# A change to a kernel

A Trainium2 kernel in raw Bass. Each change is traced through the code before it is run; then its result is given, and at the end why.

## The inputs

The reference program's inputs, by name, type and shape:

~~~text
L0_attn_hidden_states: float32 [2, 1024, 512]
L0_attn_Wq: float32 [4096, 512]
L0_attn_Wk: float32 [1024, 512]
L0_attn_Wv: float32 [1024, 512]
L0_attn_Wo: float32 [512, 4096]
L0_ffn_Wq: float32 [64, 512]
L0_ffn_Wr: float32 [48, 64]
L0_ffn_aux_keys: float32 [128, 64]
L0_ffn_aux_values: float32 [128, 512]
L0_ffn_Wvd: float32 [32, 512]
L0_ffn_Wvu: float32 [512, 32]
L0_ffn_Wu1: float32 [128, 512]
L0_ffn_bu1: float32 [128]
L0_ffn_Wu2: float32 [1, 128]
L0_ffn_bu2: float32 [1]
L0_ffn_gate_w1: float32 []
L0_ffn_gate_bias: float32 []
L0_ffn_log_rel: float32 [128]
L1_attn_Wq: float32 [512, 512]
L1_attn_Wk: float32 [512, 128]
L1_attn_Wv: float32 [512, 128]
L1_attn_Wo: float32 [512, 512]
L1_ffn_W: float32 [512, 512]
L1_ffn_bias: float32 [512]
L1_ffn_A: float32 [16, 16, 512]
L1_ffn_Bf: float32 [16, 512, 16]
L1_ffn_coeffs: float32 [16]
L1_ffn_scales: float32 [16]
~~~

## The kernel

This version passes the check below. Parts that the changes do not touch are left out, as marked.

~~~python
from contextlib import ExitStack
import numpy as np
import concourse.bass as bass
from concourse import mybir
F = mybir.dt.float32
R = mybir.dt.float32r
BF = mybir.dt.bfloat16
ALU = mybir.AluOpType
ACT = mybir.ActivationFunctionType
AX = mybir.AxisListType
P = 128
B, S, E = 2, 1024, 512
NT = S // P
EC = E // P
H0, KV0, D0 = 32, 8, 128
GQ = H0 // KV0
KV1, D1 = 8, 16
# ... lines 18 to 26 left out
ST1 = 4 * D1 + 2
ONE = 1
V1W = 32
def build(nc, a, out):
    ctx = ExitStack()
    with ctx:
        def sbuf(stack, name, shape, dt=F):
            return stack.enter_context(nc.sbuf_tensor(name, shape, dt))
        def sem(name):
            return ctx.enter_context(nc.semaphore(name))
        ident = sbuf(ctx, "ident", [P, P])
        ident_r = sbuf(ctx, "ident_r", [P, P], R)
        ident_b = sbuf(ctx, "ident_b", [P, P], BF)
        mask_ge = sbuf(ctx, "mask_ge", [P, P], BF)
        mask_le = sbuf(ctx, "mask_le", [P, P], BF)
# ... lines 42 to 55 left out
        psum = ctx.enter_context(nc.psum_tensor("psum", [P, 8, 512], F))
# ... lines 57 to 94 left out
        with phb:
# ... lines 96 to 110 left out
            k_f = sbuf(phb, "k_f", [P, S])
            w_st = sbuf(phb, "w_st", [P, 2, 512])
            wq_hi = sbuf(phb, "wq_hi", [P, 2, 512], R)
            wq_lo = sbuf(phb, "wq_lo", [P, 2, 512], R)
            wk_hi = sbuf(phb, "wk_hi", [P, 512], R)
            wk_lo = sbuf(phb, "wk_lo", [P, 512], R)
            wv_hi = sbuf(phb, "wv_hi", [P, 512], R)
            wv_lo = sbuf(phb, "wv_lo", [P, 512], R)
            wo_hi = sbuf(phb, "wo_hi", [P, 2, 512], R)
            wo_lo = sbuf(phb, "wo_lo", [P, 2, 512], R)
            stat = sbuf(phb, "stat", [P, 3, 4])
        phd = ExitStack()
        with phd:
            q1 = sbuf(phd, "q1", [P, NT, E])
            k1 = sbuf(phd, "k1", [P, NT, KV1 * D1])
            v1 = sbuf(phd, "v1", [P, NT, KV1, D1 + 1])
            g1 = sbuf(phd, "g1", [P, NT, E])
            bias_b = sbuf(phd, "bias_b", [P, E])
            phc = ExitStack()
            with phc:
                gx = sbuf(phc, "gx", [P, NT, E])
                w1_f = sbuf(phc, "w1_f", [P, EC, W1N + E])
                w1_hi = sbuf(phc, "w1_hi", [P, EC, W1N + E], R)
                w1_lo = sbuf(phc, "w1_lo", [P, EC, W1N + E], R)
                st1 = sbuf(phc, "st1", [P, NT, 6])
                mv1 = sbuf(phc, "mv1", [P, NT, 2])
                rs1 = sbuf(phc, "rs1", [P, NT])
                ra = sbuf(phc, "ra", [P, QK1])
# ... lines 139 to 155 stand in the diff
            "x_loaded", "wa_loaded", "wa_hi_done", "wa_lo_done", "xn_ready", "xT_psum", "xT_hi_done", "xT_lo_done",
            "z_psum", "gelu_in", "gelu_exp", "query_psum", "query_done", "router_psum", "sc_done", "gate_in",
            "gate_exp", "att_in", "att_exp", "att_ready", "eT_psum", "eT_done", "aux_psum", "g0_lin", "g0_exp",
            "g0_ready", "g0_stored",
            "tabs_loaded", "w_loaded0", "w_loaded1", "w_hi_done", "w_ready", "prep_psum", "raw_ready", "swapped", "roped",
            "prep_hi", "prep_done", "v_psum", "v_evac", "scores_ready", "negmax_ready", "exp_done", "recip_ready",
            "ta_full", "tb_full", "ta_evac", "tb_evac", "pv_done", "o_norm", "o_hi_done", "o_lo_done",
# ... lines 163 to 169 stand in the diff
            "sync": ("y_stored0", "y_stored1",),
            "vector": ("y_ready", "xT_lo_done", "tb_evac", "o_norm", "oproj_evac", "qm_max", "pv1_evac", "roped", "qkv_evac", "ffn_lin", "g0_lin",),
            "scalar": ("raw_ready", "exp_done", "ta_evac", "qt_evac", "km_exp", "ctxT_evac", "o_hi_done", "v_evac",),
            "gpsimd": ("w_ready",),
            "tensor": ("pv_done", "scores_ready", "tb_full", "oproj_psum", "qt_psum", "km_psum", "qm_psum", "pv1_psum",),
# ... lines 175 to 178 left out
        def hilo(pe, dst, lhs, rhs, start=True, stop=True):
            (lh, ll), (rh, rl) = lhs, rhs
            pe.matmul(dst, ll, rh, start=start, stop=False)
            pe.matmul(dst, lh, rl, start=False, stop=False)
            return pe.matmul(dst, lh, rh, start=False, stop=stop)
# ... lines 184 to 186 left out
        def w_items(prefetch):
            return [(t, *W_STEP[t]) for t in sorted(W_STEP)
                    if prefetch or t in (1, 5, 7, 9, 30, 31)]
        def w_index(prefetch, kind, j):
            return [x[1:] for x in w_items(prefetch)].index((kind, j)) + 1
        def prep_steps(prefetch):
            own = [(j + 1, 8 * j + 2, 8 * j + 4) for j in range(GQ - 1)]
            return own + ([(4, 24, 25), (5, 27, 28)] if prefetch else [])
# ... lines 195 to 198 left out
        def pv_parts(t):
            c = (t - 6) // 4
            return (c, (t - 6) % 4) if t >= 6 else None
# ... lines 202 to 207 stand in the diff
            give_credit(sp, "sync")
            x_view = a["x"].rearrange("(t p) e -> p t e", p=P)
# ... lines 210 to 217 left out
            for dst, src in pro:
                sp.dma_start(dst, src).then_inc(s["pro_loaded"], 16)
# ... lines 220 to 225 left out
            with sp.Fori(0, B) as b:
# ... lines 227 to 239 left out
                def load_unit(kind, j, g, slot, busy_until):
                    src = w_src[kind]
# ... lines 242 to 244 left out
                    sp.dma_start(w_st[:, slot, :], src[n, :, :]).then_inc(s[f"w_loaded{slot}"], 16)
# ... lines 246 to 270 left out
                sp.dma_start(q1[:], xb).then_inc(s["xx_loaded"], 16)
# ... lines 272 to 274 left out
                sp.wait_ge(s["ffn_done"], NT * (b + 1))
                sp.dma_start(wo1[:], a["wo1"]).then_inc(s["wo1_loaded"], 16)
# ... lines 277 to 284 left out
        def _(pool):
# ... lines 286 to 292 left out
            for m in (ident, ident_b):
                pool.affine_select(out=m[:], in_=m[:], compare_op=ALU.not_equal, fill=1.0, base=0,
                                   pattern=[[-1, P]], channel_multiplier=1)
            pool.affine_select(out=mask_ge[:], in_=mask_ge[:], compare_op=ALU.is_ge, fill=NEG, base=0,
                               pattern=[[1, P]], channel_multiplier=-1)
            pool.affine_select(out=mask_le[:], in_=mask_le[:], compare_op=ALU.is_ge, fill=NEG, base=0,
# ... lines 299 to 306 left out
            with pool.Fori(0, B) as b:
                G0 = b * KV0
                def split_lo(u, kind, j):
# ... lines 310 to 312 left out
                    pool.tensor_tensor(lo, w_st[:, slot, :], hi.bitcast(F), ALU.subtract).then_inc(s["w_ready"], 1)
                for i, (kind, j) in enumerate(W_PRE):
                    split_lo((10 * G0 + i, i), kind, j)
                def group(G, prefetch):
                    for i, (t, kind, j) in enumerate(w_items(prefetch)):
                        split_lo((10 * G + 4 + i, i), kind, j)
                with pool.Fori(0, KV0 - 1) as g:
                    group(G0 + g, True)
# ... lines 321 to 326 stand in the diff
            bank = lambda i: psum[:, i, :]
            pe.wait_ge(s["consts"], 2)
# ... lines 329 to 346 left out
            with pe.Fori(0, B) as b:
                G0 = b * KV0
                pe.wait_ge(s["y_ready"], ONE + NT * b)
                def transposed(t, src, base):
                    pe.wait_ge(s["xn_ready"], base + t + 1)
                    pe.wait_ge(s["xT_lo_done"], ONE + base + max(t - 1, 0))
                    for c in range(EC):
                        last = pe.matmul(bank(t % 2)[:, c * P:(c + 1) * P], src[:, t, c * P:(c + 1) * P], ident[:],
# ... lines 355 to 397 left out
                def group(G, prefetch):
# ... lines 399 to 407 left out
                    def scores(t):
# ... lines 409 to 412 left out
                        sl = 2 * (t % 2)
# ... lines 414 to 416 left out
                        for bi, (lo, n) in enumerate(((0, 512), (512, KEYS - 512))):
                            dst = psum[:, sl + bi, 0:n]
# ... lines 419 to 425 left out
                    def transposes(t):
                        qi = t % NT
                        sl = t % 3
# ... lines 429 to 431 left out
                        for kb in range(NT):
                            if kb == qi:
                                src = stat[:, 2, t % 4:t % 4 + 1].broadcast_to([P, P])
                            else:
                                c = (kb - qi - 1) % NT
                                src = probs[:, sl, c * P:(c + 1) * P]
# ... lines 438 to 442 left out
                    def pv(c, part):
# ... lines 444 to 451 left out
                        for i in (2 * part, 2 * part + 1):
                            kb = pv_keys(c)[i]
# ... lines 454 to 461 left out
                    def oproj(pair, tt, dst):
                        first = 4 * pair + (3 if tt < 4 else 4)
                        if tt % 4 == 0:
                            pe.wait_ge(s["o_lo_done"], CG * G + first)
                            if tt == 0:
                                for i in (0, 1):
                                    pe.wait_ge(s["w_ready"], ONE + wbase + w_index(prefetch, "o", 2 * pair + i))
# ... lines 469 to 472 left out
                    for t in range(TG):
# ... lines 474 to 497 left out
                        if t in preps:
                            pr, half = preps[t]
# ... lines 500 to 523 left out
                for i, p in enumerate(("k", "q")):
                    pe.wait_ge(s["w_ready"], ONE + 10 * G0 + i + 1)
                    for half in range(2):
                        pe.wait_ge(s["raw_ready"], ONE + 10 * G0 + 2 * i + half)
                        prep_lump(None, half, w_slot(p, 0))
                with pe.Fori(0, KV0 - 1) as g:
# ... lines 530 to 532 left out
                for t in range(NT + 1):
                    if t < NT:
                        transposed(t, gx, 2 * NT * b + NT)
                    if t >= 1:
# ... lines 537 to 540 left out
                        if u >= 2:
                            pe.wait_ge(s["qkv_evac"], ONE + NT * b + u - 1)
                            pe.wait_ge(s["ffn_lin"], ONE + NT * b + u - 1)
# ... lines 544 to 546 left out
                                            (w1_hi[:, c, lo:lo + n], w1_lo[:, c, lo:lo + n]), c == 0, c == EC - 1)
                        last.then_inc(s["qkv_psum"], 1)
                        for c in range(EC):
# ... lines 550 to 615 stand in the diff
                    if t < NT:
                        pe.wait_ge(s["ctxT_evac"], ONE + NT * b + max(t - 1, 0))
                        for c in range(EC):
                            last = pe.matmul(psum[:, t % 2, c * P:(c + 1) * P], ctx1[:, t, c * P:(c + 1) * P], ident[:],
                                             start=True, stop=True, is_transpose=True)
                        last.then_inc(s["ctxT_psum"], 1)
                    if t >= 1:
# ... lines 623 to 625 left out
                        for c in range(EC):
                            last = pe.matmul(bank(2 + u % 2), ctxT[:, c, u * P:(u + 1) * P], wo1[:, c, :],
# ... lines 628 to 630 left out
        def _(act):
            give_credit(act, "scalar")
            act.wait_ge(s["consts"], 2)
            act.activation(ident_r[:], ident[:], ACT.Copy)
            act.wait_ge(s["pro_stats"], 3)
            act.activation(pr_sm[:, 7 * B * NT:7 * B * NT + 1], pr_sm[:, 0:1], ACT.Copy).then_inc(s["pro_act"], 1)
            act.activation(pr_sm[:, 7 * B * NT + 1:7 * B * NT + 2], pr_sm[:, 0:1], ACT.Copy).then_inc(s["pro_act"], 1)
# ... lines 638 to 640 left out
            with act.Fori(0, B) as b:
                G0 = b * KV0
                def hi_of(t, base):
                    act.wait_ge(s["xT_psum"], base + t + 1)
                    act.activation(xT_hi[:, :, t * P:(t + 1) * P], psum[:, t % 2, :].rearrange("p (c n) -> p c n", c=EC),
                                   ACT.Copy).then_inc(s["xT_hi_done"], 1)
                act.wait_ge(s["wa_loaded"], 16 * (b + 1))
                act.activation(wa_hi[:], wa_f[:], ACT.Copy).then_inc(s["wa_hi_done"], 1)
# ... lines 649 to 661 left out
                act.activation(sc[:], rep[:], ACT.Exp).then_inc(s["att_exp"], 1)
                act.wait_ge(s["eT_psum"], b + 1)
                act.activation(eT[:].rearrange("p t n -> p (t n)"),
                               psum[:, 2:4, :].rearrange("p a n -> p (a n)"), ACT.Copy).then_inc(s["eT_done"], 1)
# ... lines 666 to 670 left out
                def w_hi(idx, i, kind, j):
                    act.wait_ge(s[f"w_loaded{i % 2}"], 16 * (idx + 1))
                    act.activation(w_slot(kind, j)[0], w_st[:, i % 2, :], ACT.Copy).then_inc(s["w_hi_done"], 1)
                def raw_copy(p, half):
                    act.wait_ge(s["prep_psum"], 2 * p + half + 1)
# ... lines 676 to 679 left out
                def q_hi(p, j, free):
                    act.wait_ge(s["roped"], ONE + p + 1)
                    act.wait_ge(s["scores_ready"], ONE + free)
                    act.activation(qT_hi[:, j % 2, :], q_f[:], ACT.Copy).then_inc(s["prep_hi"], 1)
# ... lines 684 to 689 left out
                def group(G, prefetch):
# ... lines 691 to 709 left out
                    def o_hi(c):
                        j, half = c // 2, c % 2
                        act.wait_ge(s["o_norm"], ONE + CG * G + c + 1)
                        act.wait_ge(s["oproj_psum"], ONE + 2 * NT * G + (0 if j < 2 else 4 + 4 * half))
                        act.activation(oT_hi[:, j % 2, 512 * half:512 * half + 512], o_f[:], ACT.Copy)\
                            .then_inc(s["o_hi_done"], 1)
                    for t in range(TG):
                        exp(t)
                        if t == 1:
                            for half in range(2):
                                act.wait_ge(s["v_psum"], 2 * G + half + 1)
# ... lines 721 to 725 left out
                        if t in raws:
                            pr, half = raws[t]
# ... lines 728 to 750 left out
                    if prefetch:
# ... lines 752 to 756 left out
                for p in range(2):
                    for half in range(2):
                        raw_copy(5 * G0 + p, half)
                k_hi(G0)
                q_hi(5 * G0 + 1, 0, TG * G0)
                with act.Fori(0, KV0 - 1) as g:
# ... lines 763 to 765 left out
                act.activation(w1_hi[:], w1_f[:], ACT.Copy).then_inc(s["w1_hi_done"], 1)
                for t in range(NT + 1):
                    if t < NT:
                        hi_of(t, 2 * NT * b + NT)
                    if t >= 1:
# ... lines 771 to 818 stand in the diff
                                   ACT.Copy).then_inc(s["ctxT_evac"], 1)
        @block.vector
        def _(dve):
            give_credit(dve, "vector")
            N2 = B * NT
            def sm(i, n=N2):
# ... lines 825 to 832 left out
            dve.tensor_scalar(sm(0), mv0[:, :, 1], LN_EPS, None, ALU.add).then_inc(s["pro_stats"], 1)
            dve.memset(sm(6, 2), 0.0)
            dve.wait_ge(s["pro_loaded"], 16 * 16)
            dve.tensor_tensor(pr_mix[:], pr_cs[:, :, 0], pr_cs[:, :, 1], ALU.mult)
            dve.drain()
            for k in range(2):
                last = dve.tensor_scalar(pr_b[:, k, :], pr_b[:, k, :], pr_mix[:, k:k + 1], None, ALU.mult)
                last.then_inc(s["pro_stats"], 1)
            dve.wait_ge(s["pro_pow"], 1)
            dve.tensor_tensor(sm(2), rstd0[:], rstd0[:], ALU.mult)
            dve.drain()
            dve.tensor_tensor(sm(1), sm(2), mv0[:, :, 1], ALU.mult).then_inc(s["pro_stats"], 1)
# ... lines 845 to 864 left out
            with dve.Fori(0, B) as b:
                G0 = b * KV0
                def lo_of(t, base):
                    dve.wait_ge(s["xT_hi_done"], base + t + 1)
                    dve.tensor_tensor(xT_lo[:, :, t * P:(t + 1) * P], psum[:, t % 2, :].rearrange("p (c n) -> p c n", c=EC),
                                      xT_hi[:, :, t * P:(t + 1) * P].bitcast(F), ALU.subtract).then_inc(s["xT_lo_done"], 1)
                dve.wait_ge(s["x_loaded"], 16 * (b + 1))
                dve.wait_ge(s["wa_hi_done"], b + 1)
                dve.tensor_tensor(wa_lo[:], wa_f[:], wa_hi[:].bitcast(F), ALU.subtract).then_inc(s["wa_lo_done"], 1)
# ... lines 874 to 878 left out
                for t in range(NT):
                    dve.tensor_scalar(xn[:, t, :], acc[:, t, :], mean[:, t:t + 1], rstd[:, t:t + 1],
                                      ALU.subtract, ALU.mult).then_inc(s["xn_ready"], 1)
# ... lines 882 to 893 left out
                dve.tensor_tensor(zt[:], zt[:], zb[:], ALU.mult).then_inc(s["gelu_in"], 1)
# ... lines 895 to 908 left out
                dve.tensor_scalar(sig, sig, 0.5, scal_b[:, 0:1], ALU.mult, ALU.add).then_inc(s["gate_in"], 1)
# ... lines 910 to 920 left out
                dve.tensor_scalar(u, u, scal_b[:, 1:2], scal_b[:, 2:3], ALU.mult, ALU.add).then_inc(s["gate_in"], 1)
# ... lines 922 to 948 left out
                dve.tensor_reduce(ssum, sc[:], AX.X, ALU.add).then_inc(s["att_ready"], 1)
# ... lines 950 to 954 left out
                for t in range(NT):
                    dve.wait_ge(s["aux_psum"], NT * b + t + 1)
                    dve.scalar_tensor_tensor(xn[:, t, :], psum[:, 4 + t % 2, :], coef[:, t:t + 1], xn[:, t, :],
                                             ALU.mult, ALU.add).then_inc(s["g0_lin"], 1)
# ... lines 959 to 966 left out
                def rope(p, dst):
# ... lines 968 to 970 left out
                    dve.tensor_tensor(swp[:], swp[:], sinT[:], ALU.mult).then_inc(s["rope_mul"], 1)
                    dve.wait_ge(s["rope_mul"], p + 1)
                    dve.tensor_tensor(dst[:], dst[:], swp[:], ALU.add).then_inc(s["roped"], 1)
# ... lines 974 to 982 left out
                def group(G, prefetch):
# ... lines 984 to 992 left out
                    def recip(t):
                        dve.wait_ge(s["exp_done"], ONE + TG * G + t + 1)
                        dve.reciprocal(stat[:, 2, t % 4:t % 4 + 1], stat[:, 1, t % 4:t % 4 + 1]).then_inc(s["recip_ready"], 1)
# ... lines 996 to 1009 left out
                    def o_lo(c):
                        j, half = c // 2, c % 2
                        dve.wait_ge(s["o_hi_done"], ONE + CG * G + c + 1)
                        sl = (slice(None), j % 2, slice(512 * half, 512 * half + 512))
                        dve.tensor_tensor(oT_lo[sl], o_f[:], oT_hi[sl].bitcast(F), ALU.subtract).then_inc(s["o_lo_done"], 1)
                    def add_out(pair, tt):
                        dve.wait_ge(s["acc_zero"], b + 1)
                        dve.wait_ge(s["oproj_psum"], ONE + 2 * NT * G + NT * pair + tt + 1)
# ... lines 1018 to 1074 left out
                dve.tensor_tensor(w1_lo[:], w1_f[:], w1_hi[:].bitcast(F), ALU.subtract).then_inc(s["w1_lo_done"], 1)
                dve.memset(v1[:, :, :, D1:D1 + 1], 1.0)
                dve.wait_ge(s["x1_rstd"], b + 1)
                def qkv_out(u):
                    dve.wait_ge(s["qkv_psum"], NT * b + u + 1)
                    dve.wait_ge(s["qkv_evac"], ONE + NT * b + u)
                    both = psum[:, 2 + 2 * (u % 2):4 + 2 * (u % 2), :].rearrange("p a n -> p (a n)")
                    nh = QK1 // D1
                    qk = both[:, 0:QK1].rearrange("p (h k d) -> p h k d", k=2, d=D1 // 2)
                    tab = lambda lo, n: cs1[:, u, lo:lo + n].unsqueeze(1).broadcast_to([P, nh, n])
                    rbv = rb[:].rearrange("p (h k d) -> p h k d", k=2, d=D1 // 2)
                    dve.tensor_tensor(ra[:].rearrange("p (h d) -> p h d", d=D1),
                                      both[:, 0:QK1].rearrange("p (h d) -> p h d", d=D1), tab(0, D1), ALU.mult)
                    dve.tensor_tensor(rbv[:, :, 0, :], qk[:, :, 1, :], tab(D1, D1 // 2), ALU.mult)
                    dve.tensor_tensor(rbv[:, :, 1, :], qk[:, :, 0, :], tab(D1 + D1 // 2, D1 // 2), ALU.mult)
                    dve.tensor_copy(v1[:, u, :, 0:D1], both[:, QK1:W1N].rearrange("p (g d) -> p g d", d=D1))
                    dve.drain()
                    dve.tensor_tensor(q1[:, u, :], ra[:, 0:E], rb[:, 0:E], ALU.add)
                    dve.tensor_tensor(k1[:, u, :], ra[:, E:QK1], rb[:, E:QK1], ALU.add).then_inc(s["qkv_evac"], 1)
                    dve.wait_ge(s["ffn_psum"], NT * b + u + 1)
                    dve.tensor_tensor(g_lin[:, u % 2, :], psum[:, 6 + u % 2, :], bias_b[:], ALU.add).then_inc(s["ffn_lin"], 1)
                def silu(u):
                    dve.wait_ge(s["ffn_exp"], NT * b + u + 1)
                    dve.scalar_tensor_tensor(g1[:, u, :], g_exp[:, u % 2, :], 1.0, g_lin[:, u % 2, :],
                                             ALU.add, ALU.mult).then_inc(s["ffn_done"], 1)
                for t in range(NT + 2):
                    if t < NT:
                        dve.tensor_scalar(gx[:, t, :], acc[:, t, :], mv1[:, t, 0:1], rs1[:, t:t + 1],
                                          ALU.subtract, ALU.mult).then_inc(s["xn_ready"], 1)
                        lo_of(t, 2 * NT * b + NT)
                    if 1 <= t <= NT:
                        qkv_out(t - 1)
# ... lines 1107 to 1154 stand in the diff
                        dve.wait_ge(s[f"y_stored{t % 2}"], ONE + 8 * NT * b + 16 * (t // 2))
                    dve.scalar_tensor_tensor(y_sb[:, t % 2, :], psum[:, 2 + t % 2, :], 0.5, g1[:, t, :],
                                             ALU.mult, ALU.mult)
                    dve.drain()
                    dve.tensor_tensor(y_sb[:, t % 2, :], y_sb[:, t % 2, :], acc[:, t, :], ALU.add).then_inc(s["y_ready"], 1)
def tables():
    t = np.arange(S, dtype=np.float32)
# ... lines 1162 to 1166 left out
    inv1 = (np.float32(1.0) / np.float32(500000.0) ** (np.arange(0, D1, 2, dtype=np.float32) / np.float32(D1))).astype(np.float32)
    f1 = (t[:, None] * inv1[None, :]).astype(np.float32).astype(np.float64)
    r1 = float(D1) ** -0.25
    cs1 = np.concatenate([np.cos(f1), np.cos(f1), -np.sin(f1), np.sin(f1)], 1) * r1
    cs1 = cs1.reshape(NT, P, 2 * D1).transpose(1, 0, 2)
    return {k: np.ascontiguousarray(v, dtype=np.float32) for k, v in (("cosT", cosT), ("sinT", sinT), ("cs1", cs1))}
def padded(w, rows, cols):
    o = np.zeros((rows, cols), np.float32)
# ... lines 1175 to 1219 left out
~~~

## The check

Each version is built for the chip and then run in the instruction-level simulator with its race detector on. The run must end, and the outputs must be finite and agree with the reference within bounds. A version can fail by a data race, a semaphore race, a deadlock, NaN or inf, wrong values, a read of memory that it has not written, or a refusal by the build. The simulator fills memory that was never written with NaN and refuses most reads of bytes that still belong to an earlier tile.

## Change 1, to the kernel above

~~~diff
--- before.py
+++ after.py
@@ -139,17 +139,19 @@
                 rb = sbuf(phc, "rb", [P, QK1])
                 g_lin = sbuf(phc, "g_lin", [P, 2, E])
                 g_exp = sbuf(phc, "g_exp", [P, 2, E])
-            q_st = sbuf(phd, "q_st", [P, 2, NT, ST1], R)
+            q_st = sbuf(phd, "q_st", [P, 2, NT, GQ, ST1], R)
             k_st = sbuf(phd, "k_st", [P, NT, ST1], R)
-            kT1 = sbuf(phd, "kT1", [P, S], R)
-            qTa = sbuf(phd, "qTa", [P, S], R)
+            kT1 = sbuf(phd, "kT1", [P, 2, S], R)
+            qTa = sbuf(phd, "qTa", [P, 2, S], R)
             qTb = sbuf(phd, "qTb", [P, 2, S], R)
             nm1 = sbuf(phd, "nm1", [P, 2, NT])
             rc1 = sbuf(phd, "rc1", [P, NT])
-            pT1 = sbuf(phd, "pT1", [P, 2, NT * (NT + 1) // 2, P])
             ctx1 = sbuf(phd, "ctx1", [P, NT, E])
+            wo1 = sbuf(phd, "wo1", [P, EC, E])
+            php = ExitStack()
+            with php:
+                pT1 = sbuf(php, "pT1", [P, 2, NT * (NT + 1) // 2, P])
             ctxT = sbuf(phd, "ctxT", [P, EC, S])
-            wo1 = sbuf(phd, "wo1", [P, EC, E])
             y_sb = sbuf(phd, "y_sb", [P, 2, E])
         s = {n: sem(n) for n in (
             "consts", "pro_loaded", "pro_x", "pro_mm", "pro_evac", "pro_act", "pro_stats", "pro_pow", "pro_weff",
@@ -163,7 +165,7 @@
             "oproj_psum", "oproj_evac", "acc_zero", "pt_zero", "rope_mul",
             "gx_loaded", "x1_ready", "x1_stats", "x1_rstd", "w1_loaded", "w1_hi_done", "w1_lo_done", "qkv_psum",
             "qkv_evac", "ffn_psum", "ffn_lin", "ffn_exp", "ffn_done", "xx_loaded", "x1_mul",
-            "wo1_loaded", "st_hi", "st_ready", "qt_psum", "qt_evac", "kt_evac", "qm_psum", "qm_max", "nm_ready",
+            "wo1_loaded", "st_ready", "qt_psum", "qt_evac", "qm_psum", "qm_max", "nm_ready",
             "km_psum", "km_exp", "pv1_psum", "pv1_evac", "ctxT_psum", "ctxT_evac", "y_psum", "y_ready", "y_stored0", "y_stored1",
         )}
         credited = {
@@ -202,6 +204,16 @@
         def pv_keys(c):
             own = 4 * (c % 2)
             return [(own + 4) % 8 + i for i in range(4)] + [own + i for i in range(4)]
+        PH, XL, XP = 2 * GQ, 8, 4 * 2 * GQ + 4
+        NPAIR = KV1 // 2
+        QCH = NT + NT // 2
+        def x_turns(j, prefetch):
+            return [w for w, there in (("T1", prefetch or j + 2 < PH), ("K", j % GQ == 1 and (prefetch or j < GQ)),
+                                       ("T2", prefetch or j + 1 < PH)) if there]
+        def x_at(j, what, prefetch):
+            return XL + 2 * (sum(len(x_turns(i, prefetch)) for i in range(j)) + x_turns(j, prefetch).index(what))
+        def q_chunks():
+            return [(i, bi, min(512, (i + 1) * P - 512 * bi)) for i in reversed(range(NT)) for bi in range((i + 4) // 4)]
         block = ctx.enter_context(nc.Block())
         @block.sync
         def _(sp):
@@ -321,6 +333,34 @@
                 group(G0 + KV0 - 1, False)
                 pool.wait_ge(s["x1_stats"], b + 1)
                 pool.tensor_tensor(rs1[:], rs1[:], minus_half[:], ALU.pow).then_inc(s["x1_rstd"], 1)
+                pool.wait_ge(s["qkv_evac"], ONE + NT * (b + 1))
+                pool.wait_ge(s["ffn_done"], NT * (b + 1))
+                def stacks(g, par):
+                    k_src = k1[:].rearrange("p t (g d) -> p t g d", d=D1)[:, :, g, :]
+                    q_src = q1[:].rearrange("p t (g j d) -> p t g j d", j=GQ, d=D1)[:, :, g, :, :]
+                    for o in (0, 1):
+                        pool.tensor_copy(k_st[:, :, o * D1:(o + 1) * D1], k_src)
+                    for o in (0, 2):
+                        pool.tensor_copy(q_st[:, par, :, :, o * D1:(o + 1) * D1], q_src)
+                    pool.memset(k_st[:, :, 4 * D1:ST1].bitcast(F), 1.0)
+                    pool.memset(q_st[:, par, :, :, 4 * D1:ST1].bitcast(F), 0.0)
+                    pool.drain()
+                    for o in (2, 3):
+                        last = pool.tensor_tensor(k_st[:, :, o * D1:(o + 1) * D1], k_src, k_st[:, :, 0:D1].bitcast(F),
+                                                  ALU.subtract)
+                    last.then_inc(s["st_ready"], 1)
+                    for o in (1, 3):
+                        last = pool.tensor_tensor(q_st[:, par, :, :, o * D1:(o + 1) * D1], q_src,
+                                                  q_st[:, par, :, :, 0:D1].bitcast(F), ALU.subtract)
+                    last.then_inc(s["st_ready"], 1)
+                for par in range(2):
+                    if par == 1:
+                        pool.wait_ge(s["qt_psum"], ONE + XP * NPAIR * b + 2)
+                    stacks(par, par)
+                with pool.Fori(0, NPAIR - 1) as n:
+                    for par in range(2):
+                        pool.wait_ge(s["qt_psum"], ONE + XP * (NPAIR * b + n) + x_at(GQ * par + 2, "T2", True) + 2)
+                        stacks(2 * n + 2 + par, par)
         @block.tensor
         def _(pe):
             give_credit(pe, "tensor")
@@ -550,66 +590,95 @@
                             last = hilo(pe, bank(6 + u % 2), xT(c, u * P, (u + 1) * P),
                                         (w1_hi[:, c, W1N:], w1_lo[:, c, W1N:]), c == 0, c == EC - 1)
                         last.then_inc(s["ffn_psum"], 1)
-                X, QM, KM, Y = 0, 2, 4, 6
-                def stack_T(src, evac_count):
-                    pe.wait_ge(s["qt_evac"], ONE + evac_count)
-                    for t in range(NT):
-                        last = pe.matmul(psum[0:ST1, X + t // 4, (t % 4) * P:(t % 4 + 1) * P].bitcast(R), src[:, t, :],
+                QM, KM, X, Y = 0, 2, 6, 7
+                def stack_T(src, half, x):
+                    pe.wait_ge(s["qt_evac"], ONE + x)
+                    for i in range(4):
+                        last = pe.matmul(psum[0:ST1, X, i * P:(i + 1) * P].bitcast(R), src[:, 4 * half + i, :],
                                          ident_r[:], start=True, stop=True, is_transpose=True)
                     last.then_inc(s["qt_psum"], 1)
-                with pe.Fori(0, KV1) as g:
-                    G = b * KV1 + g
-                    pe.wait_ge(s["qkv_evac"], ONE + NT * (b + 1))
-                    pe.wait_ge(s["ffn_lin"], ONE + NT * (b + 1))
-                    pe.wait_ge(s["st_ready"], 5 * G + 1)
-                    stack_T(k_st, 8 * G)
-                    for step in range(GQ + 2):
-                        ha, hb, hc = step, step - 1, step - 2
-                        if ha < GQ:
-                            pe.wait_ge(s["st_ready"], 5 * G + 2 + ha)
-                            if ha == 0:
-                                pe.wait_ge(s["kt_evac"], G + 1)
-                            stack_T(q_st[:, ha % 2], 8 * G + 2 * ha)
-                            pe.wait_ge(s["qt_evac"], ONE + 8 * G + 2 * ha + 1)
-                        if 0 <= hb < GQ:
-                            pe.wait_ge(s["qt_evac"], ONE + 8 * G + 2 * hb + 2)
-                        for i in range(NT):
-                            if ha < GQ:
-                                n = (i + 1) * P
-                                pe.wait_ge(s["qm_max"], ONE + NT * (GQ * G + ha) + i)
-                                for bi in range((n + 511) // 512):
-                                    w = min(512, n - 512 * bi)
-                                    diag = 512 * bi + w == n
-                                    last = pe.matmul(psum[:, QM + bi, 0:w], qTa[0:ST1, i * P:(i + 1) * P],
-                                                     kT1[0:ST1, 512 * bi:512 * bi + w], start=True, stop=not diag)
-                                    if diag:
-                                        last = pe.matmul(psum[:, QM + bi, w - P:w], ident_b[:], mask_le[:],
-                                                         start=False, stop=True)
-                                last.then_inc(s["qm_psum"], 1)
-                            if 0 <= hb < GQ:
-                                n = S - i * P
-                                pe.wait_ge(s["km_exp"], ONE + NT * (GQ * G + hb) + i)
-                                for bi in range((n + 511) // 512):
-                                    w = min(512, n - 512 * bi)
-                                    q0 = i * P + 512 * bi
-                                    last = pe.matmul(psum[:, KM + bi, 0:w], kT1[0:ST1, i * P:(i + 1) * P],
-                                                     qTb[0:ST1, hb % 2, q0:q0 + w], start=True, stop=bi > 0)
-                                    if bi == 0:
-                                        last = pe.matmul(psum[:, KM, 0:P], ident_b[:], mask_ge[:], start=False, stop=True)
-                                last.then_inc(s["km_psum"], 1)
-                            if 0 <= hc < GQ:
-                                if i == 0:
-                                    pe.wait_ge(s["km_exp"], ONE + NT * (GQ * G + hc + 1))
-                                    pe.wait_ge(s["pv1_evac"], ONE + GQ * G + hc)
-                                for kb in range(i + 1):
-                                    off = kb * NT - kb * (kb - 1) // 2 + (i - kb)
-                                    last = pe.matmul(psum[:, Y, i * V1W:i * V1W + D1 + 1], pT1[:, hc % 2, off, :],
-                                                     v1[:, kb, g, :], start=(kb == 0), stop=(kb == i))
-                        if 0 <= hc < GQ:
-                            last.then_inc(s["pv1_psum"], 1)
-                        if ha < GQ:
-                            pe.wait_ge(s["nm_ready"], GQ * G + ha + 1)
-                            stack_T(q_st[:, ha % 2], 8 * G + 2 * ha + 1)
+                def q_scores(j, h, c):
+                    i, bi, w = q_chunks()[c]
+                    pe.wait_ge(s["qm_max"], ONE + QCH * h + (c - 1 if c >= 2 else 0))
+                    diag = 512 * bi + w == (i + 1) * P
+                    last = pe.matmul(psum[:, QM + c % 2, 0:w], qTa[0:ST1, j % 2, i * P:(i + 1) * P],
+                                     kT1[0:ST1, (j // GQ) % 2, 512 * bi:512 * bi + w], start=True, stop=not diag)
+                    if diag:
+                        last = pe.matmul(psum[:, QM + c % 2, w - P:w], ident_b[:], mask_le[:], start=False, stop=True)
+                    last.then_inc(s["qm_psum"], 1)
+                def k_scores(j, h, i):
+                    n = S - i * P
+                    pe.wait_ge(s["km_exp"], ONE + NT * h + (i - 1 if i >= 2 else 0))
+                    sl = KM + 2 * (i % 2)
+                    for bi in range((n + 511) // 512):
+                        w = min(512, n - 512 * bi)
+                        q0 = i * P + 512 * bi
+                        last = pe.matmul(psum[:, sl + bi, 0:w], kT1[0:ST1, (j // GQ) % 2, i * P:(i + 1) * P],
+                                         qTb[0:ST1, j % 2, q0:q0 + w], start=True, stop=bi > 0)
+                        if bi == 0:
+                            last = pe.matmul(psum[:, sl, 0:P], ident_b[:], mask_ge[:], start=False, stop=True)
+                    last.then_inc(s["km_psum"], 1)
+                def pv1(j, h, g, i):
+                    pe.wait_ge(s["km_exp"], ONE + NT * h + i + 1)
+                    if i == 0:
+                        pe.wait_ge(s["pv1_evac"], ONE + h)
+                    for kb in range(i + 1):
+                        off = kb * NT - kb * (kb - 1) // 2 + (i - kb)
+                        last = pe.matmul(psum[:, Y, i * V1W:i * V1W + D1 + 1], pT1[:, j % 2, off, :],
+                                         v1[:, kb, g, :], start=(kb == 0), stop=(kb == i))
+                    if i == NT - 1:
+                        last.then_inc(s["pv1_psum"], 1)
+                def pair(N, n, prefetch):
+                    for j in range(PH):
+                        h = PH * N + j
+                        turns = x_turns(j, prefetch)
+                        one = "T2" in turns
+                        g = 2 * n + j // GQ
+                        for k in range(NT):
+                            if k > 0:
+                                k_scores(j, h, k)
+                            if one and k < QCH // 2:
+                                q_scores(j + 1, h + 1, 2 * k)
+                                q_scores(j + 1, h + 1, 2 * k + 1)
+                            if k >= 2:
+                                pv1(j, h, g, k - 2)
+                            if "T1" in turns and k in (1, 3):
+                                if k == 1:
+                                    pe.wait_ge(s["st_ready"], 2 * (2 * N + (j + 2) // GQ + 1))
+                                stack_T(q_st[:, ((j + 2) // GQ) % 2, :, (j + 2) % GQ, :], k // 2, XP * N + x_at(j, "T1", prefetch) + k // 2)
+                            if "K" in turns and k in (4, 5):
+                                if k == 4:
+                                    pe.wait_ge(s["st_ready"], 2 * (2 * N + j // GQ + 1) + 1)
+                                stack_T(k_st, k - 4, XP * N + x_at(j, "K", prefetch) + k - 4)
+                            if "T2" in turns and k in (6, 7):
+                                if k == 6:
+                                    pe.wait_ge(s["nm_ready"], h + 2)
+                                stack_T(q_st[:, ((j + 1) // GQ) % 2, :, (j + 1) % GQ, :], k - 6, XP * N + x_at(j, "T2", prefetch) + k - 6)
+                        pv1(j, h, g, NT - 2)
+                        if one:
+                            pe.wait_ge(s["qt_evac"], ONE + XP * N + x_at(j, "T2", prefetch) + 2)
+                            k_scores(j + 1, h + 1, 0)
+                        pv1(j, h, g, NT - 1)
+                N0 = NPAIR * b
+                pe.wait_ge(s["qkv_evac"], ONE + NT * (b + 1))
+                pe.wait_ge(s["ffn_lin"], ONE + NT * (b + 1))
+                pe.wait_ge(s["st_ready"], 4 * N0 + 1)
+                for half in range(2):
+                    stack_T(k_st, half, XP * N0 + half)
+                pe.wait_ge(s["st_ready"], 4 * N0 + 2)
+                for j in range(2):
+                    for half in range(2):
+                        stack_T(q_st[:, 0, :, j, :], half, XP * N0 + 2 + 2 * j + half)
+                for c in range(QCH):
+                    q_scores(0, PH * N0, c)
+                pe.wait_ge(s["nm_ready"], PH * N0 + 1)
+                for half in range(2):
+                    stack_T(q_st[:, 0, :, 0, :], half, XP * N0 + 6 + half)
+                pe.wait_ge(s["qt_evac"], ONE + XP * N0 + XL)
+                k_scores(0, PH * N0, 0)
+                with pe.Fori(0, NPAIR - 1) as n:
+                    pair(N0 + n, n, True)
+                pair(N0 + NPAIR - 1, NPAIR - 1, False)
                 pe.wait_ge(s["wo1_loaded"], 16 * (b + 1))
                 pe.wait_ge(s["pv1_evac"], ONE + GQ * KV1 * (b + 1))
                 for t in range(NT + 1):
@@ -771,48 +840,36 @@
                         u = t - 1
                         act.wait_ge(s["ffn_lin"], ONE + NT * b + u + 1)
                         act.activation(g_exp[:, u % 2, :], g_lin[:, u % 2, :], ACT.Tanh, scale=0.5).then_inc(s["ffn_exp"], 1)
-                X, QM, KM, Y = 0, 2, 4, 6
+                QM, KM, X, Y = 0, 2, 6, 7
                 act.wait_ge(s["qkv_evac"], ONE + NT * (b + 1))
                 act.wait_ge(s["ffn_done"], NT * (b + 1))
-                with act.Fori(0, KV1) as g:
-                    G = b * KV1 + g
-                    def stack_evac(dst, n, sm):
-                        act.wait_ge(s["qt_psum"], ONE + n)
-                        act.activation(dst, psum[0:ST1, X:X + 2, :].rearrange("p a n -> p (a n)"), ACT.Copy).then_inc(sm, 1)
-                    def stack_hi(dst, src, order):
-                        for o in order:
-                            last = act.activation(dst[:, :, o * D1:(o + 1) * D1], src, ACT.Copy)
-                        last.then_inc(s["st_hi"], 1)
-                    k_src = k1[:].rearrange("p t (g d) -> p t g d", d=D1)
-                    q_src = q1[:].rearrange("p t (h d) -> p t h d", d=D1)
-                    def q_hi1(j):
-                        act.wait_ge(s["qt_psum"], ONE + 9 * G + (1 + 2 * (j - 1) if j >= 2 else 0))
-                        stack_hi(q_st[:, j % 2], q_src[:, :, GQ * g + j, :], (0, 2))
-                    act.wait_ge(s["qt_psum"], ONE + 9 * G)
-                    stack_hi(k_st, k_src[:, :, g, :], (0, 1))
-                    q_hi1(0)
-                    act.wait_ge(s["km_psum"], ONE + NT * GQ * G)
-                    stack_evac(kT1[0:ST1, :], 9 * G + 1, s["kt_evac"])
-                    for step in range(GQ + 1):
-                        ha, hb = step, step - 1
-                        if ha < GQ:
-                            act.wait_ge(s["qm_psum"], ONE + NT * (GQ * G + ha))
-                            stack_evac(qTa[0:ST1, :], 9 * G + 2 + 2 * ha, s["qt_evac"])
-                            if ha + 1 < GQ:
-                                q_hi1(ha + 1)
-                        if 0 <= hb < GQ:
-                            act.wait_ge(s["pv1_psum"], ONE + GQ * G + max(hb - 1, 0))
-                            for i in range(NT):
-                                n = NT - i
-                                off = i * NT - i * (i - 1) // 2
-                                act.wait_ge(s["km_psum"], ONE + NT * (GQ * G + hb) + i + 1)
-                                act.activation(pT1[:, hb % 2, off:off + n, :].rearrange("p k n -> p (k n)"),
-                                               psum[:, KM:KM + 2, :].rearrange("p a n -> p (a n)")[:, 0:n * P],
-                                               ACT.Exp).then_inc(s["km_exp"], 1)
-                        if ha < GQ:
-                            if ha >= 2:
-                                act.wait_ge(s["km_psum"], ONE + NT * (GQ * G + ha - 1))
-                            stack_evac(qTb[0:ST1, ha % 2, :], 9 * G + 3 + 2 * ha, s["qt_evac"])
+                def stack_evac(dst, half, x):
+                    act.wait_ge(s["qt_psum"], ONE + x + 1)
+                    act.activation(dst[0:ST1, 512 * half:512 * half + 512], psum[0:ST1, X, :], ACT.Copy)\
+                        .then_inc(s["qt_evac"], 1)
+                def pair(N, prefetch):
+                    for j in range(PH):
+                        h = PH * N + j
+                        turns = x_turns(j, prefetch)
+                        for i in range(NT):
+                            n = NT - i
+                            off = i * NT - i * (i - 1) // 2
+                            act.wait_ge(s["km_psum"], ONE + NT * h + i + 1)
+                            act.activation(pT1[:, j % 2, off:off + n, :].rearrange("p k n -> p (k n)"),
+                                           psum[:, KM + 2 * (i % 2):KM + 2 * (i % 2) + 2, :]
+                                           .rearrange("p a n -> p (a n)")[:, 0:n * P],
+                                           ACT.Exp).then_inc(s["km_exp"], 1)
+                            if i == 4 and "K" in turns:
+                                stack_evac(kT1[:, (j // GQ + 1) % 2], 0, XP * N + x_at(j, "K", prefetch))
+                            if i >= 6 and "T2" in turns:
+                                stack_evac(qTb[:, (j + 1) % 2], i - 6, XP * N + x_at(j, "T2", prefetch) + i - 6)
+                N0 = NPAIR * b
+                stack_evac(kT1[:, 0], 0, XP * N0)
+                for half in range(2):
+                    stack_evac(qTb[:, 0], half, XP * N0 + 6 + half)
+                with act.Fori(0, NPAIR - 1) as n:
+                    pair(N0 + n, True)
+                pair(N0 + NPAIR - 1, False)
                 for t in range(NT):
                     act.wait_ge(s["ctxT_psum"], NT * b + t + 1)
                     act.activation(ctxT[:, :, t * P:(t + 1) * P], psum[:, t % 2, :].rearrange("p (c n) -> p c n", c=EC),
@@ -1107,48 +1164,56 @@
                     if t >= 2:
                         silu(t - 2)
                 dve.drain()
-                X, QM, KM, Y = 0, 2, 4, 6
-                dve.memset(k_st[:, :, 4 * D1:ST1].bitcast(F), 1.0)
-                with dve.Fori(0, KV1) as g:
-                    G = b * KV1 + g
-                    k_src = k1[:].rearrange("p t (g d) -> p t g d", d=D1)
-                    q_src = q1[:].rearrange("p t (h d) -> p t h d", d=D1)
-                    def stack_lo(dst, src, order, hi_at, n):
-                        dve.wait_ge(s["st_hi"], n)
-                        for o in order:
-                            last = dve.tensor_tensor(dst[:, :, o * D1:(o + 1) * D1], src,
-                                                     dst[:, :, hi_at * D1:(hi_at + 1) * D1].bitcast(F), ALU.subtract)
-                        return last
-                    def q_lo1(j):
-                        stack_lo(q_st[:, j % 2], q_src[:, :, GQ * g + j, :], (1, 3), 0, 5 * G + 2 + j)
-                        dve.memset(q_st[:, j % 2, :, 4 * D1:ST1].bitcast(F), 0.0).then_inc(s["st_ready"], 1)
-                    stack_lo(k_st, k_src[:, :, g, :], (2, 3), 0, 5 * G + 1).then_inc(s["st_ready"], 1)
-                    q_lo1(0)
-                    for step in range(GQ + 2):
-                        ha, hc = step, step - 2
-                        if ha < GQ:
-                            if ha + 1 < GQ:
-                                q_lo1(ha + 1)
-                            for i in range(NT):
-                                n = (i + 1) * P
-                                dve.wait_ge(s["qm_psum"], ONE + NT * (GQ * G + ha) + i + 1)
-                                dve.tensor_reduce(nm1[:, ha % 2, i:i + 1],
-                                                  psum[:, QM:QM + 2, :].rearrange("p a n -> p (a n)")[:, 0:n],
-                                                  AX.X, ALU.max, negate=True).then_inc(s["qm_max"], 1)
-                            dve.wait_ge(s["qm_max"], ONE + NT * (GQ * G + ha + 1))
-                            dve.wait_ge(s["qt_evac"], ONE + 8 * G + 2 * ha + 1)
-                            dve.tensor_copy(q_st[:, ha % 2, :, 4 * D1], nm1[:, ha % 2, :])
-                            dve.drain()
-                            dve.tensor_tensor(q_st[:, ha % 2, :, 4 * D1 + 1], nm1[:, ha % 2, :],
-                                              q_st[:, ha % 2, :, 4 * D1].bitcast(F), ALU.subtract).then_inc(s["nm_ready"], 1)
-                        if 0 <= hc < GQ:
-                            dve.wait_ge(s["pv1_psum"], ONE + GQ * G + hc + 1)
-                            ov = psum[:, Y, 0:NT * V1W].rearrange("p (t w) -> p t w", w=V1W)
-                            dve.reciprocal(rc1[:], ov[:, :, D1])
-                            dve.drain()
-                            dve.tensor_tensor(ctx1[:].rearrange("p t (h d) -> p t h d", d=D1)[:, :, GQ * g + hc, :],
-                                              ov[:, :, 0:D1], rc1[:].unsqueeze(2).broadcast_to([P, NT, D1]), ALU.mult)\
-                                .then_inc(s["pv1_evac"], 1)
+                QM, KM, X, Y = 0, 2, 6, 7
+                def stack_evac(dst, half, x):
+                    dve.wait_ge(s["qt_psum"], ONE + x + 1)
+                    dve.tensor_copy(dst[0:ST1, 512 * half:512 * half + 512], psum[0:ST1, X, :]).then_inc(s["qt_evac"], 1)
+                def maximum(h, c):
+                    i, bi, w = q_chunks()[c]
+                    dve.wait_ge(s["qm_psum"], ONE + QCH * h + c + 1)
+                    dve.tensor_reduce(nm1[:, bi, i:i + 1], psum[:, QM + c % 2, 0:w], AX.X, ALU.max, negate=True)\
+                        .then_inc(s["qm_max"], 1)
+                def max_rows(j, h):
+                    rows = q_st[:, (j // GQ) % 2, :, j % GQ, 4 * D1:ST1]
+                    dve.drain()
+                    dve.tensor_tensor(nm1[:, 0, 4:NT], nm1[:, 0, 4:NT], nm1[:, 1, 4:NT], ALU.min)
+                    dve.drain()
+                    dve.tensor_copy(rows[:, :, 0], nm1[:, 0, :])
+                    dve.drain()
+                    dve.tensor_tensor(rows[:, :, 1], nm1[:, 0, :], rows[:, :, 0].bitcast(F), ALU.subtract)\
+                        .then_inc(s["nm_ready"], 1)
+                def pair(N, n, prefetch):
+                    for j in range(PH):
+                        h = PH * N + j
+                        turns = x_turns(j, prefetch)
+                        one = "T2" in turns
+                        for c in range(QCH):
+                            if one:
+                                maximum(h + 1, c)
+                            if "T1" in turns and c in (3, 7):
+                                stack_evac(qTa[:, (j + 2) % 2], c // 4, XP * N + x_at(j, "T1", prefetch) + c // 4)
+                        if one:
+                            max_rows(j + 1, h + 1)
+                        if "K" in turns:
+                            stack_evac(kT1[:, (j // GQ + 1) % 2], 1, XP * N + x_at(j, "K", prefetch) + 1)
+                        dve.wait_ge(s["pv1_psum"], ONE + h + 1)
+                        ov = psum[:, Y, 0:NT * V1W].rearrange("p (t w) -> p t w", w=V1W)
+                        dve.reciprocal(rc1[:], ov[:, :, D1])
+                        dve.drain()
+                        dve.tensor_tensor(ctx1[:].rearrange("p t (h d) -> p t h d", d=D1)[:, :, PH * n + j, :],
+                                          ov[:, :, 0:D1], rc1[:].unsqueeze(2).broadcast_to([P, NT, D1]), ALU.mult)\
+                            .then_inc(s["pv1_evac"], 1)
+                N0 = NPAIR * b
+                stack_evac(kT1[:, 0], 1, XP * N0 + 1)
+                for j in range(2):
+                    for half in range(2):
+                        stack_evac(qTa[:, j], half, XP * N0 + 2 + 2 * j + half)
+                for c in range(QCH):
+                    maximum(PH * N0, c)
+                max_rows(0, PH * N0)
+                with dve.Fori(0, NPAIR - 1) as n:
+                    pair(N0 + n, n, True)
+                pair(N0 + NPAIR - 1, NPAIR - 1, False)
                 for t in range(NT):
                     dve.wait_ge(s["y_psum"], NT * b + t + 1)
                     if t >= 2:
~~~

### Trace

1. Hunks in order.
   - Allocation: `q_st` gains a GQ axis. `kT1` and `qTa` gain two slots. `wo1` moves down, and `pT1` sits in its own stack `php`, which closes before `ctxT` and `y_sb`.
   - Semaphores: `st_hi` and `kt_evac` go.
   - Helpers: `x_turns`, `x_at`, `q_chunks`.
   - Pool: `stacks` builds `k_st` and `q_st`.
   - PE: head loop rewritten on banks QM 0-1, KM 2-5, X 6, Y 7.
   - ACT: exps, `kT1` half 0, all of `qTb`.
   - DVE: maxima, `qTa`, `kT1` half 1, max rows, `ctx1`.

2. Space. From `q_st` on, the new bytes are 16896 + 2112 + 3·8192 + 64 + 32 + 16384 + 8192 = 68256. Adding `pT1` at 36864 gives 105120. The old sum was 4224 + 2112 + 4096 + 4096 + 8192 + 96 + 36864 + 16384 + 16384 + 8192 + 4096 = 104736. Growth is 384 bytes; the grand total cannot be formed from the printed lines.

3. Does `ctxT`/`y_sb` over `pT1` race? The last `pv1` raises `pv1_psum`, then DVE raises `pv1_evac`. PE waits `ONE + GQ * KV1 * (b + 1)` before the ctx transposes, and ACT writes `ctxT` only after `ctxT_psum`. `y_sb` follows `y_psum`. All `pT1` reads are behind that chain.

4. Does `y_sb` at its lower address meet next-batch writes while a store is in flight? The sync lines that would wait on `y_stored` are left out. The printed DVE code waits only from t = 2, so slot 0 in batch 1 already relies on an earlier wait elsewhere. Where it stands is unseen. This stays an open risk, not a finding.

5. `wo1` now lies at 60064..68256, inside the former `w1_lo`. Its DMA waits `ffn_done >= NT*(b+1)`, and each of those follows `ffn_psum`, hence the PE reads of `w1_lo`. No overlap in time.

6. X-turn counts. With prefetch, T1 and T2 occur at 8 steps each and K at j = 1, 5: 18 turns, 36 halves, equal to `XP = 36`. Without prefetch: T1 6, K 1, T2 7 = 14 turns, 28 halves. 8 + 28 = 36, so the last pair ends exactly at the next N0 base. Middle example, j = 1: `x_at` T1 = 8 + 2·2 = 12, K = 14, T2 = 16. PE issues T1 at k = 1, 3, K at 4, 5, T2 at 6, 7, the same order.

7. Both ACT and DVE increment `qt_evac`; can a wait be met by the wrong one? Half x is transposed only after `qt_evac >= ONE + x`, and its evacuator waits `qt_psum >= ONE + x + 1`. So one increment is possible at a time. Prologue owners: x 0 ACT, 1 DVE, 2..5 DVE, 6..7 ACT; each x has exactly one. In steps, T1 belongs to DVE, K half 0 to ACT, K half 1 to DVE, T2 to ACT. The sequence is strict.

8. Chunks: i = 7..4 give two each and i = 3..0 one each, 12 = QCH. i = 4, bi = 1 has w = 128 and is diagonal. `q_scores` c = 2 waits one maximum, c = 11 waits ten (0..9), so the bank c%2 is free. c = 0 and 1 wait for the whole previous head. The reduce reads exactly `0:w`. Row maxima from bi = 0 and 1 combine with `ALU.min` on negated values for tiles 4..7 after a drain; both copies were written.

9. PE/DVE cycle in a step? At k = 1 PE has issued chunks 0..3 and T1 half 0; DVE evacuates after c = 3. At k = 3 chunks 6, 7 and T1 half 1 are out; DVE evacuates after c = 7. Chunk 8 at k = 4 needs maxima 0..6, reachable. Chunks 10, 11 come at k = 5, then K half 1. DVE does `max_rows`, then K half 1. PE at k = 6 waits `nm_ready >= h + 2`, then `qt_evac`, both reachable.

10. PE/ACT: K half 0 is taken after exp 4, whose `k_scores(4)` precedes the stack. Then `k_scores(6)` needs exps 0..4. T2 half 0 follows exp 6 and half 1 follows exp 7; `k_scores(7)` needs exps 0..5. `pv1(j, …, 6)` needs exp 6. The next `k_scores(…, 0)` waits both T2 halves and all 8 exps, and no engine waits on something behind itself. Last step j = 7 without prefetch has no turns; DVE just waits `pv1_psum`.

11. ACT no longer waits on `pv1_psum` before overwriting `pT1[j % 2]`. Its first exp of head h waits the `k_scores` increment issued after every `pv1` of h-2. The Trainium skill's tensor engine page says MATMULs start and complete in program order, so those reads are over.

12. Slot reuse. T1 at step j writes `qTa[j%2]`, whose head j scores were issued in step j-1; scores in step j use the other slot. T2 writes `qTb[(j+1)%2]`, last read for j-1. K at j = 1 writes `kT1[1]`, unused since the previous pair; at j = 5 it writes `kT1[0]`, last read at step 3. Reads after an evacuation are covered by the later `stack_T` wait in the same step (those of T2 by the `qt_evac` wait before the next `k_scores(…, 0)`), or in the prologue by x 6 waiting for x 0..5.

13. Pool: group g raises `st_ready` to 2g+1 (k) and 2g+2 (q), 16 per batch = 4·NPAIR. T1 at j = 6 waits 2(2N+3), group 2N+2. Pool builds it after T2 of step 2, the last read of `q_st[0]`. For par 1 the wait is T2 of step 6, behind K at j = 5, so `k_st` is free. The prologue par 1 waits two halves, both of `k_st`. At j = 2 T1 needs group 2N+1, built before or during the previous pair. No cycle.

14. Max rows: pool zeroes columns 64:66 before its drain and before `st_ready`. DVE writes them only after that head's T1 has been evacuated by DVE itself. T1 therefore carries zeros, T2 the maxima, and `k_st` carries ones. The low part follows a drain.

15. Pool reads `q1`, `k1` after `qkv_evac` and `ffn_done`; its operands are in SBUF with at most three free dims, and `k_st`/`q_st` overlie `gx` and `w1_f`, whose readers finished. Copying fp32 into float32r on pool is a new cast; the Trainium skill does not say how it rounds there. The visible DVE code uses the same kind of output with `tensor_copy`, though that does not prove the pool case.

16. PSUM: X, KM and Y reuse earlier banks after `qkv_evac` and `ffn_lin`. QM takes banks 0-1. Bank 7 is rewritten only after `pv1_evac >= ONE + h`, and each `pv1` column group closes before the next starts, so clearing flags there harms nothing. The later ctx stage waits for everything.

17. Weighing: no fault is established. The riskiest new access is ACT's exp into `pT1[:, j % 2]` without its old wait, closed by `act.wait_ge(s["km_psum"], ONE + NT * h + i + 1)` together with PE order. Remaining doubts are the unseen `y_stored` wait, the pool cast and 384 bytes of space. The forecast is a pass.

Verdict before the run: it passes the check (chance of passing: 81 in 100).

### Result

The version passed the check.

## Why change 1 passed

A near version deadlocked:

~~~text
DeadlockException: Deadlock detected!
simulate(): machine quiescent with 16 timeline(s) still parked — deadlock:
  Core 0: ACT waits for PE, PE waits for ACT.
  The program has branches, so an instruction said to be still to come may never run.
  Core 0: ACT is stuck at I-8885 (Activation, kernel.py:845): qt_psum (Sem183) is 141 and must be >= 144. PE I-3891 (Matmult, kernel.py:595) adds 1 on each pass of its loop, and PE is stuck in that loop at I-6719; 71 more instructions would add to it.
  Core 0: PE is stuck at I-6719 (Matmult, kernel.py:595): qt_evac (Sem184) is 141 and must be >= 143. ACT I-8242 (Activation, kernel.py:845) adds 1 on each pass of its loop, a
~~~

From that version to this one (the hunks that bear on the fault; 4 others are left out):

~~~diff
--- before.py
+++ after.py
@@ -208,7 +208,9 @@
         NPAIR = KV1 // 2
         QCH = NT + NT // 2
-        def x_at(j, what):
-            n = XL + 4 * j + 2 * (j > 1) + 2 * (j > 1 + GQ)
-            return n + {"T1": 0, "K": 2, "T2": 4 if j % GQ == 1 else 2}[what]
+        def x_turns(j, prefetch):
+            return [w for w, there in (("T1", prefetch or j + 2 < PH), ("K", j % GQ == 1 and (prefetch or j < GQ)),
+                                       ("T2", prefetch or j + 1 < PH)) if there]
+        def x_at(j, what, prefetch):
+            return XL + 2 * (sum(len(x_turns(i, prefetch)) for i in range(j)) + x_turns(j, prefetch).index(what))
         def q_chunks():
             return [(i, bi, min(512, (i + 1) * P - 512 * bi)) for i in reversed(range(NT)) for bi in range((i + 4) // 4)]
@@ -640,19 +643,19 @@
                             if k >= 2:
                                 pv1(j, h, g, k - 2)
-                            if two and k in (1, 3):
+                            if "T1" in turns and k in (1, 3):
                                 if k == 1:
                                     pe.wait_ge(s["st_ready"], 2 * (2 * N + (j + 2) // GQ + 1))
-                                stack_T(q_st[:, ((j + 2) // GQ) % 2, :, (j + 2) % GQ, :], k // 2, XP * N + x_at(j, "T1") + k // 2)
-                            if j % GQ == 1 and (prefetch or j < GQ) and k in (4, 5):
+                                stack_T(q_st[:, ((j + 2) // GQ) % 2, :, (j + 2) % GQ, :], k // 2, XP * N + x_at(j, "T1", prefetch) + k // 2)
+                            if "K" in turns and k in (4, 5):
                                 if k == 4:
                                     pe.wait_ge(s["st_ready"], 2 * (2 * N + j // GQ + 1) + 1)
-                                stack_T(k_st, k - 4, XP * N + x_at(j, "K") + k - 4)
-                            if one and k in (6, 7):
+                                stack_T(k_st, k - 4, XP * N + x_at(j, "K", prefetch) + k - 4)
+                            if "T2" in turns and k in (6, 7):
                                 if k == 6:
                                     pe.wait_ge(s["nm_ready"], h + 2)
-                                stack_T(q_st[:, ((j + 1) // GQ) % 2, :, (j + 1) % GQ, :], k - 6, XP * N + x_at(j, "T2") + k - 6)
+                                stack_T(q_st[:, ((j + 1) // GQ) % 2, :, (j + 1) % GQ, :], k - 6, XP * N + x_at(j, "T2", prefetch) + k - 6)
                         pv1(j, h, g, NT - 2)
                         if one:
-                            pe.wait_ge(s["qt_evac"], ONE + XP * N + x_at(j, "T2") + 2)
+                            pe.wait_ge(s["qt_evac"], ONE + XP * N + x_at(j, "T2", prefetch) + 2)
                             k_scores(j + 1, h + 1, 0)
                         pv1(j, h, g, NT - 1)
@@ -856,8 +860,8 @@
                                            .rearrange("p a n -> p (a n)")[:, 0:n * P],
                                            ACT.Exp).then_inc(s["km_exp"], 1)
-                            if i == 4 and j % GQ == 1 and (prefetch or j < GQ):
-                                stack_evac(kT1[:, (j // GQ + 1) % 2], 0, XP * N + x_at(j, "K"))
-                            if i >= 6 and (prefetch or j + 1 < PH):
-                                stack_evac(qTb[:, (j + 1) % 2], i - 6, XP * N + x_at(j, "T2") + i - 6)
+                            if i == 4 and "K" in turns:
+                                stack_evac(kT1[:, (j // GQ + 1) % 2], 0, XP * N + x_at(j, "K", prefetch))
+                            if i >= 6 and "T2" in turns:
+                                stack_evac(qTb[:, (j + 1) % 2], i - 6, XP * N + x_at(j, "T2", prefetch) + i - 6)
                 N0 = NPAIR * b
                 stack_evac(kT1[:, 0], 0, XP * N0)
~~~

The fragile place is the last pair of a batch, `pair(N0 + NPAIR - 1, NPAIR - 1, False)`. `stack_T` waits `qt_evac` at `ONE + x`, so the numbers x must have no gap, while that pair drops some turns. `x_at` now sums `len(x_turns(i, prefetch))`, counting only turns that take place. At j = 5 without prefetch, the earlier steps hold 2 + 3 + 2 + 2 + 2 = 11 turns. T1 sits at 8 + 22 = 30 and T2 at 32.

The near version skipped the K turn at j = 5 but still used `"T2": 4 if j % GQ == 1 else 2`, giving T2 = 30 + 4 = 34. In batch 0 the last pair has N = 3 and XP * N = 108. Both counters then stand at 1 + 108 + 32 = 141. PE waits for 1 + 108 + 34 = 143, and ACT for 1 + 108 + 34 + 1 = 144. These are exactly the values in the message: PE lacks the two K halves, which nobody issues; ACT lacks those two and the T2 half that PE holds back. T1's absence at j = 6 would have opened another gap; that was not run.

The rule comes from the code and the message: every awaited count must be produced by instructions that can still run. The new totals agree: 36 halves per prefetching pair, and 8 + 28 = 36 for the prologue plus last pair.

The trace in hindsight. The forecast was right. Step 6 decided it: it counted 18 turns with prefetch and 14 without, and closed the batch at 36. Steps 7, 9 and 10 added one owner per half and no cycle between engines. On recount, one clause of step 12 is false: the prologue's `q_scores(0, PH * N0, c)` are issued before x 6, so their reads of `kT1[:, 0]` and `qTa[:, 0]` (x 0..3) are covered by the wait of x 5 for x 0..4; x 6 covers only the later reads of `qTa[:, 1]`. The order still holds, so the forecast is not affected. Step 4 rested on left-out sync lines and step 15 left the Pool cast to float32r open; step 2 could not form the space total. The pass settles that the build fits the space and accepts the cast, and that the simulator found no race on `y_sb`. How the cast rounds on a chip is not run.

To carry over. When unrolled steps number their waits by a closed formula and a final trip drops some of them, recount the numbering for that trip and check that each awaited value has an increment and that the end meets the next base.
